# A change to a kernel

A Trainium2 kernel in raw Bass. Each change is traced through the code before it is run; then its result is given, and at the end why.

## The inputs

From the reference program:

~~~python
kernel_name = 'mk_gnn_preln_d4_gnn_r32_cd4fd2'
~~~

The reference program's inputs, by name, type and shape:

~~~text
x: float32 [3125, 64]
src: int32 [53125]
dst: int32 [53125]
edge_attr_64: float32 [53125, 64]
edge_weight: float32 [53125]
L1_gnn_W: float32 [64, 64]
L1_gnn_b: float32 [64]
L2_gnn_W_self: float32 [64, 64]
L2_gnn_W_neigh: float32 [64, 64]
L3_gnn_msg_W1: float32 [192, 128]
L3_gnn_msg_b1: float32 [128]
L3_gnn_msg_W2: float32 [128, 64]
L3_gnn_msg_b2: float32 [64]
L3_gnn_node_W1: float32 [128, 128]
L3_gnn_node_b1: float32 [128]
L3_gnn_node_W2: float32 [128, 64]
L3_gnn_node_b2: float32 [64]
L3_gnn_ln_scale: float32 [64]
L3_gnn_ln_offset: float32 [64]
~~~

## The kernel

This version passes the check below. Parts that the changes do not touch are left out, as marked.

~~~python
from contextlib import ExitStack
import concourse.bass as bass
from concourse import mybir
F32 = mybir.dt.float32
F16 = mybir.dt.float16
BF16 = mybir.dt.bfloat16
I32 = mybir.dt.int32
ALU = mybir.AluOpType
ACT = mybir.ActivationFunctionType
AX = mybir.AxisListType
N = 3125
E = 53125
D = 64
HID = 128
P = 128
NC = -(-N // P)
# ... lines 17 to 21 left out
G = 4
Q = 4
# ... lines 24 to 28 left out
W = 128
# ... lines 30 to 33 left out
PW = 20
PC = NC * PW
PS = 8
ITB = PAIRS // PS
AW = N - 1 + PW
# ... lines 39 to 42 left out
TK = T + KC
LOW = 2048.0
NOWHERE = 4000
# ... lines 46 to 51 stand in the diff
PIECES = (slice(0, 7), slice(7, 13), slice(13, 19), slice(19, NC))
BANKS = tuple(slice(4 * k, min(4 * k + 4, NC)) for k in range(ROUNDS))
THR = SUBS * NC
FILLS = 10
IT1 = 12
NB = (T - IT1 * Q * G) // (2 * PS)
T1 = IT1 * Q * G
# ... lines 59 to 61 left out
SUMS1 = Q * IT1 + PS * NB
assert NB == IT1 + 2 and NB % 2 == 0
assert PAIRS == PS * ITB and AW % 2 == 0 and AW >= WIDE and THR >= NC
GP = 125
PASS_DEG, PASS_L0, PASS_L1, PASS_L2, PASS_L3 = 0, 1, 4, 5, 6
NPASS = 7
def general_path(nc, sem, base_row, x, src, dst, edge_attr, edge_weight, w1, b1, w2s, w2n, mw1, mb1, mw2, mb2,
                 nw1, nb1, nw2, nb2, ln_scale, ln_offset, out):
    with ExitStack() as ctx:
        def sb(name, shape, dt=F32):
            return ctx.enter_context(nc.sbuf_tensor(name, shape, dt))
# ... lines 73 to 87 left out
        iota_p = sb("general_iota_p", [P, 1])
# ... lines 89 to 109 left out
        hs = sb("general_hs", [GP, NC, D])
# ... lines 111 to 126 left out
        X = sb("general_X", [P, Q, G, 2 * D])
# ... lines 128 to 135 left out
        msg = sb("general_msg", [P, 2, G, D])
        big = ctx.enter_context(nc.psum_tensor("general_big", [P, 4, 512], F32))
        seg = ctx.enter_context(nc.psum_tensor("general_seg", [P, 4, 512], F32))
# ... lines 139 to 143 left out
        gathered = [sem(f"gathered{q}") for q in range(Q)]
# ... lines 145 to 157 left out
        acc_step = sem("acc_step")
# ... lines 159 to 162 left out
        rstd_in, rstd_out = sem("rstd_in"), sem("rstd_out")
        gathers_begun = sem("gathers_begun")
        tail_loaded = sem("tail_loaded")
        ev = sem
        def on_sync(sp):
# ... lines 168 to 187 left out
            sp.dma_start(pr_table[N:N + W, :], ident[:, :]).then_inc(ev("pr_stored"), 16)
# ... lines 189 to 192 left out
            sp.dma_start(pr_table[0:N, :].rearrange("(p c) h -> p c h", c=NC), pr_sb[:, :, :]).then_inc(ev("pr_stored"), 16)
            sp.wait_ge(ev("pr_stored"), 32)
            sp.wait_ge(drel_stored, 32)
            def l3_loads(it, q, base, edges):
                sp.wait_ge(seg_done[q], 1 + PASS_L3 * IT + it)
                if edges == G * P:
                    sp.dma_start(X[:, q, :, D:2 * D],
                                 edge_attr[bass.ds(base * P, G * P), :].rearrange("(j e) d -> e j d", e=P)).then_inc(edges_loaded[q], 16)
                else:
                    whole = edges // P
                    sp.dma_start(X[:, q, 0:whole, D:2 * D],
                                 edge_attr[base * P:(base + whole) * P, :].rearrange("(j e) d -> e j d", e=P)).then_inc(tail_loaded, 16)
                    sp.wait_ge(tail_loaded, 16)
                    sp.dma_start(X[0:edges - whole * P, q, whole, D:2 * D],
                                 edge_attr[(base + whole) * P:E, :]).then_inc(edges_loaded[q], 16)
                sp.dma_start(drel_bc[:, q, :], drel_flat[bass.ds(base * P, G * P)].partition_broadcast(P)).then_inc(drel_loaded[q], 16)
# ... lines 209 to 211 left out
                for j in range(G):
                    sp.dma_start(prw[:, q, j, :], pr_table[bass.ds(nodes[j], W), :]).then_inc(prw_loaded[q], 16)
# ... lines 214 to 221 left out
        def on_gpsimd(pool):
# ... lines 223 to 226 left out
            pool.iota(iota_i[:, :], [[1, P]], base=0, channel_multiplier=0).then_inc(pool_chain, 1)
            pool.iota(iota_ip[:, :], [[1, 1]], base=0, channel_multiplier=1).then_inc(pool_chain, 1)
            pool.wait_ge(pool_chain, 3)
            pool.affine_select(out=ident[:, :], in_=ident[:, :], compare_op=ALU.not_equal, fill=1.0,
                               base=0, pattern=[[-1, P]], channel_multiplier=1).then_inc(fills, 1)
            pool.tensor_copy(iota_row[:, :], iota_i[:, :]).then_inc(fills, 1)
            pool.tensor_copy(iota_p[:, :], iota_ip[:, :]).then_inc(fills, 1)
# ... lines 234 to 236 left out
            pool.memset(X[:, :, :, :], 0.0).then_inc(fills, 1)
            def powers(k):
                pool.wait_ge(rstd_in, k)
                pool.tensor_tensor(st_b[:, :], st_a[:, :], neg_half[0:GP, :], ALU.pow).then_inc(rstd_out, 1)
            def gathers(g):
                pool.wait_ge(table_stored, 16 * (g + 1))
                with pool.Fori(0, IT) as it:
                    for q in range(Q):
                        pool.wait_ge(idx_ready[q], g * IT + it + 1)
                        pool.wait_ge(seg_done[q], 1 + (g + 1) * IT + it)
                        pool.sem_inc(gathers_begun, 1)
                        for j in range(G):
                            pool.indirect_dma_start(
                                out=X[:, q, j, 0:D], out_offset=None, in_=table,
                                in_offset=bass.IndirectOffsetOnAxis(ap=idx[:, q, j:j + 1], axis=0)).then_inc(gathered[q], 16)
# ... lines 252 to 264 left out
        def evacuate_h(act, layer):
            for k in range(ROUNDS):
                chunks = min(4, NC - 4 * k)
                act.wait_ge(ev(f"h_ps_{layer}"), k + 1)
                nc.scalar.copy(h_t[:, 4 * k:4 * k + chunks, :],
                               seg[0:D, k % 4, 0:chunks * GP].rearrange("d (c p) -> d c p", p=GP)).then_inc(ev(f"h_t_{layer}"), 1)
        def on_scalar(act):
            for free in x_t_ready + hid_ready + msg_ready:
                act.sem_inc(free, 1)
            def copy_idx(n, g, it, q):
                act.wait_ge(seg_done[q], 1 + n)
                nc.scalar.copy(idx[:, q, :], src_i[:, bass.ds(it * (Q * G) + q * G, G)]).then_inc(idx_ready[q], 1)
# ... lines 277 to 289 left out
            for k in range(ROUNDS):
                chunks = min(4, NC - 4 * k)
# ... lines 292 to 476 left out
        def on_vector(dve):
# ... lines 478 to 480 left out
            def link(op):
                links[0] += 1
                op.then_inc(dve_chain, 1)
                dve.wait_ge(dve_chain, links[0])
# ... lines 485 to 491 left out
            def normalize(dst_, src_):
# ... lines 493 to 497 left out
                dve.tensor_scalar(st_a[:, :], st_c[:, :], 1.0 / D, EPS, ALU.mult, ALU.add).then_inc(rstd_in, 1)
# ... lines 499 to 505 left out
            def edge_pass(n, weighted=False, acc=acc_t, rows=D, l3=False):
                with dve.Fori(0, IT) as it:
                    for q in range(Q):
                        base = it * (Q * G) + q * G
# ... lines 510 to 518 left out
                        if l3:
                            dve.wait_ge(drel_loaded[q], (it + 1) * 16)
                            dve.tensor_scalar(onehot_t[:, q, :], drel_bc[:, q, :], iota_p[:, 0:1], None, ALU.is_equal).then_inc(onehot_t_ready[q], 1)
                    for q in range(Q):
                        base = it * (Q * G) + q * G
                        bank = q % 2 if l3 else q
# ... lines 525 to 528 left out
                        for j in range(G):
                            dve.wait_ge(acc_step, Q * G + n * T + base + j)
                            window = acc[:, bass.ds(nodes[j], W)]
                            dve.tensor_tensor(window, window, seg[0:rows, bank, j * W:(j + 1) * W], ALU.add).then_inc(acc_step, 1)
            dve.wait_ge(ld_edges, 9 * 16)
            dve.tensor_copy(src_t[:, :, :], raw_src[:, :, :]).then_inc(ev("src_t_ready"), 1)
            dve.tensor_tensor(drel_t[:, :, :], raw_dst[:, :, :], raw_dst[:, :, 0:1].broadcast_to([P, 4, P]), ALU.subtract).then_inc(ev("drel_t_ready"), 1)
# ... lines 536 to 552 left out
            dve.tensor_copy(st_a[:, :], rdeg[:, :]).then_inc(rstd_in, 1)
# ... lines 554 to 562 left out
            dve.tensor_scalar(st_a[:, :], st_c[:, :], 1.0, None, ALU.add).then_inc(rstd_in, 1)
# ... lines 564 to 567 left out
            for g in range(3):
                clear_acc()
                dve.sem_inc(table_ready, 1)
# ... lines 571 to 582 left out
            dve.sem_inc(table_ready, 1)
# ... lines 584 to 587 left out
            for k in range(ROUNDS):
                chunks = min(4, NC - 4 * k)
                dve.wait_ge(ev("conv1_ps"), k + 1)
                dve.tensor_copy(h_t[:, 4 * k:4 * k + chunks, :],
                                seg[0:D, k % 4, 0:chunks * GP].rearrange("d (c p) -> d c p", p=GP)).then_inc(ev("conv1_t"), 1)
# ... lines 593 to 599 left out
            dve.sem_inc(table_ready, 1)
            dve.sem_inc(ev("h_L2"), 1)
# ... lines 602 to 606 left out
            dve.wait_ge(ev("neigh_out"), 1)
# ... lines 608 to 613 left out
            dve.sem_inc(table_ready, 1)
            dve.sem_inc(ev("h_L3"), 1)
# ... lines 616 to 622 left out
            dve.tensor_tensor(xs[:, :, :], xs[:, :, :], hs[:, :, :], ALU.add).then_inc(ev("out_ready"), 1)
        return {'sync': on_sync, 'gpsimd': on_gpsimd, 'scalar': on_scalar, 'tensor': on_tensor, 'vector': on_vector}
def dense_path(nc, sem, base_row, pair_row, x, src, dst, edge_attr, edge_weight, w1, b1, w2s, w2n, mw1, mb1, mw2, mb2,
               nw1, nb1, nw2, nb2, ln_scale, ln_offset, out):
    with ExitStack() as ctx:
        def sb(name, shape, dt=F32):
            return ctx.enter_context(nc.sbuf_tensor(name, shape, dt))
# ... lines 630 to 636 left out
        def carve(phase, n):
            at = carved[phase]
            carved[phase] = at + n
            assert at + n <= NC * AW // 2
            return a_words[:, at:at + n]
# ... lines 642 to 655 left out
        iota_p = sb("iota_p", [P, 1])
# ... lines 657 to 659 left out
        iota_r = sb("iota_r", [P, PC], F16)
# ... lines 661 to 695 left out
        hs = h_nb[:, :, D:2 * D]
# ... lines 697 to 716 left out
        X = carve("l3", Q * G * 2 * D).rearrange("p (q j d) -> p q j d", q=Q, j=G)
        onehot3 = carve("l3", Q * G * GW).rearrange("p (q j w) -> p q j w", q=Q, j=G)
        onehot_t = carve("l3", Q * G * P // 2)[0:RP, :].bitcast(BF16).rearrange("p (q e) -> p q e", q=Q)
        drel_bc = carve("l3", Q * G * P)[0:RP, :].rearrange("p (q e) -> p q e", q=Q)
        prw = carve("l3", Q * HID // 2)[0:RP, :].bitcast(BF16).rearrange("p (q h) -> p q h", q=Q)
        x_t = carve("l3", 2 * G * P).rearrange("p (r e) -> p r e", r=2)
        hid_t = carve("l3", 2 * G * P).rearrange("p (r e) -> p r e", r=2)
# ... lines 724 to 729 stand in the diff
        ones_bf = carve("l3", P // 2).bitcast(BF16)
        mb1_sb = carve("l3", 1)
        mw2_sb = carve("l3", D)
        mb2_bc = carve("l3", G * D)
        mb2_rest = carve("l3", G * D)
        mb2_parts = carve("l3", 3 * G * D // 2).bitcast(BF16).rearrange("p (k d) -> p k d", k=3)
        mb2_sum = carve("l3", G * D // 2).bitcast(BF16)
        nw1_ah = carve("l3", HID)
        nb1_sb = carve("l3", 1)
# ... lines 739 to 746 left out
        def carve1(n):
            at = place[0]
# ... lines 749 to 760 left out
        seg = ctx.enter_context(nc.psum_tensor("seg", [P, 4, 512], F32))
# ... lines 762 to 771 left out
        gathered = [sem(f"gathered{q}") for q in range(Q)]
# ... lines 773 to 785 left out
        acc_step = sem("acc_step")
        dve_chain = sem("dve_chain")
        pool_chain = sem("pool_chain")
        table_ready, table_stored = sem("table_ready"), sem("table_stored")
        gathers_begun = sem("gathers_begun")
        tail_loaded = sem("tail_loaded")
# ... lines 792 to 797 stand in the diff
        def per_node(v):
            return v[:, :].rearrange("p (c a) -> p c a", a=1).broadcast_to([P, NC, D])
        def load_nodes(eng, row, at, n, top):
            _, v = nc.values_load_multi_w_load_instructions(
                row[0:1, bass.ds(at, n)], engines=[eng.engine], min_val=0, max_val=top,
                skip_runtime_bounds_check_because="node or tile numbers, bounded where they were made")
# ... lines 804 to 809 left out
        def load_edges(sp):
# ... lines 811 to 820 left out
            sp.dma_start(xs[0:LASTN, NC - 1, :], x[(NC - 1) * P:N, :]).then_inc(ld_x, 16)
# ... lines 822 to 844 left out
        def on_sync(sp):
# ... lines 846 to 861 left out
            for a, b in ((mw1_se[0:D, :], mw1[0:D, :]), (mw1_se[D:2 * D, :], mw1[2 * D:3 * D, :]),
# ... lines 863 to 865 left out
                         (nb2_bc, nb2.partition_broadcast(P)),
                         (scale_bc, ln_scale.partition_broadcast(P)), (offset_bc, ln_offset.partition_broadcast(P)),
                         *((mb2_bc[:, j * D:(j + 1) * D], mb2.partition_broadcast(P)) for j in range(G))):
                sp.dma_start(a, b).then_inc(ld_l3, 16)
            for k, cols in enumerate(HALVES):
                sp.wait_ge(table_ready, k + 3)
                sp.dma_start(table_nodes[:, cols, :], hs[:, cols, :]).then_inc(table_stored, 16)
            sp.wait_ge(ev("pr_ready"), 1)
            sp.dma_start(pr_table.rearrange("(c p) h -> p c h", p=P), pr_parts.rearrange("p c k h -> p c (k h)")).then_inc(ev("pr_stored"), 16)
# ... lines 875 to 880 stand in the diff
                                 edge_attr[bass.ds(base * P, G * P), :].rearrange("(j e) d -> e j d", e=P)).then_inc(edges_loaded[q], 16)
                else:
                    whole = edges // P
                    sp.dma_start(X[:, q, 0:whole, D:2 * D],
                                 edge_attr[base * P:(base + whole) * P, :].rearrange("(j e) d -> e j d", e=P)).then_inc(tail_loaded, 16)
                    sp.wait_ge(tail_loaded, 16)
                    sp.dma_start(X[0:edges - whole * P, q, whole, D:2 * D],
                                 edge_attr[(base + whole) * P:E, :]).then_inc(edges_loaded[q], 16)
                sp.dma_start(drel_bc[:, q, :], drel_flat[bass.ds(base * P, G * P)].partition_broadcast(RP)).then_inc(drel_loaded[q], 16)
                node = load_nodes(sp, base_row, base, 1, N - 1)[0]
                sp.dma_start(prw[:, q, :], pr_table[bass.ds(node, GW), :].rearrange("r (k h) -> (r k) h", k=3)).then_inc(prw_loaded[q], 16)
# ... lines 892 to 900 left out
            sp.dma_start(out[(NC - 1) * P:N, :], xs[0:LASTN, NC - 1, :]).then_inc(ev("out_stored"), 16)
            sp.wait_ge(ev("out_stored"), 48)
        def pad_edges(pool):
# ... lines 904 to 912 left out
            pool.affine_select(out=ident[:, :], in_=ident[:, :], compare_op=ALU.not_equal, fill=1.0,
                               base=0, pattern=[[-1, P]], channel_multiplier=1).then_inc(fills, 1)
# ... lines 915 to 921 left out
        def on_gpsimd(pool):
# ... lines 923 to 927 left out
            def gathers(g, rows, slot_free):
                pool.wait_ge(table_stored, 32 * (g + 1))
                with pool.Fori(0, (IT1, IT)[g]) as it:
                    for q in range(Q):
                        pool.wait_ge(idx_ready[q], g * IT1 + it + 1)
# ... lines 933 to 938 stand in the diff
            def rows_summed(it, q):
                pool.wait_ge(seg_done[q], 1 + it)
            def rows_transposed(it, q):
# ... lines 942 to 945 left out
            pool.tensor_tensor(drel_t.rearrange("p (c e) -> p c e", e=P), dst_t.rearrange("p (c e) -> p c e", e=P),
                               group_base_f.rearrange("p (c a) -> p c a", a=1).broadcast_to([P, 4, P]),
                               ALU.subtract).then_inc(ev("drel_t_ready"), 1)
# ... lines 949 to 951 left out
            pool.tensor_tensor(total, xs[:, :, :], per_node(st_c), ALU.subtract).then_inc(ev("centred0"), 1)
# ... lines 953 to 956 left out
            pool.memset(A[:, :, N - PW:AW], 0.0).then_inc(ev("edges_cleared"), 1)
# ... lines 958 to 963 left out
            pool.sem_inc(ev("w_parts_ready"), 1)
# ... lines 965 to 967 left out
            def chunk_distance(c):
                firsts = load_nodes(pool, first_row, c * SUBS, SUBS, T)
                pool.wait_ge(hot_d_ready, c)
                for u in range(SUBS):
                    pool.tensor_tensor(rel[:, u * KS:(u + 1) * KS], dst_c[:, bass.ds(firsts[u], KS)],
                                       chunk_start[:, bass.ds(c, 1)].broadcast_to([P, KS]), ALU.subtract).then_inc(ev("rel_ready"), 1)
                pool.wait_ge(hot_d_used, c)
                for u in range(SUBS):
                    pool.tensor_copy(w_near[:, u * KS:(u + 1) * KS, :], w_parts[:, bass.ds(firsts[u], KS), :]).then_inc(ev("w_near_ready"), 1)
# ... lines 977 to 981 left out
        def steps(eng, stages):
            longest = max(lag for lag, _ in stages)
            peeled = -(-longest // Q)
            def one_step(it, s, first, last):
                for lag, f in stages:
                    if first <= s - lag < last:
                        f(it + (s - lag) // Q, (s - lag) % Q)
            for s in range(peeled * Q):
                one_step(0, s, 0, GROUPS)
            with eng.Fori(peeled, IT) as it:
                for s in range(Q):
                    one_step(it, s, -longest, Q)
            for s in range(longest):
                one_step(IT, s, -longest, 0)
        def copy_idx(it, q):
            nc.scalar.copy(idx[:, q, :], src_i[:, bass.ds(it * (Q * G) + q * G, G)]).then_inc(idx_ready[q], 1)
        def on_scalar(act):
            for free in x_t_ready + hid_ready + msg_ready:
                act.sem_inc(free, 1)
            act.sem_inc(window_kept, 4)
# ... lines 1002 to 1014 left out
            def keep_windows(it, degrees):
                bases = load_nodes(act, pair_row, it * PS, PS, N - 1)
                for k in range(PS):
# ... lines 1018 to 1021 left out
                    if degrees and k == PS - 2:
                        act.wait_ge(hot_d_used, it)
                        nc.scalar.copy(deg[:, bass.ds(it - 1, 1), :], seg[:, 0:1, 0:4]).then_inc(ev("deg_kept"), 1)
# ... lines 1025 to 1029 left out
            def copy_sums(n):
                for k in range(ROUNDS):
# ... lines 1032 to 1035 left out
                    nc.scalar.copy(sums_t[:, k % 2, 0:cols], seg[:, 2 + k % 2, 0:cols]).then_inc(ev("sums_t"), 1)
# ... lines 1037 to 1041 left out
            for k in range(ROUNDS):
                n = min(4, NC - 4 * k) * P
                act.wait_ge(ev("conv1_ps"), k + 1)
                nc.scalar.copy(acc_t[:, 4 * k * P:4 * k * P + n], seg[0:D, k % 2, 0:n]).then_inc(ev("conv1_t"), 1)
# ... lines 1046 to 1070 left out
            for q in range(Q):
                act.wait_ge(seg_done[q], 1 + IT1)
                copy_idx(0, q)
            copy_sums(3)
            for k in range(ROUNDS):
# ... lines 1076 to 1079 left out
                nc.scalar.copy(turn2_ring[:, k % 2, 0:n], seg[:, k % 2, 0:n]).then_inc(ev("h_t_L2"), 1)
            for k in range(ROUNDS):
                n = min(4, NC - 4 * k) * P
                act.wait_ge(ev("h_ps_L3"), k + 1)
                nc.scalar.copy(h_t[:, 4 * k * P:4 * k * P + n], seg[D:2 * D, k % 4, 0:n]).then_inc(ev("h_t_L3"), 1)
            def pr_cols(k):
                return slice(4 * k, min(4 * k + 4, NC))
            for k in range(ROUNDS + 1):
                if k < ROUNDS:
                    act.wait_ge(ev("pr_ps"), k + 1)
                    nc.scalar.copy(pr_parts[:, pr_cols(k), 0, :], pr_round(k)).then_inc(ev("pr_high"), 1)
                if k:
                    act.wait_ge(ev("pr_copied"), k)
                    nc.scalar.copy(pr_parts[:, pr_cols(k - 1), 1, :], pr_rest[:, pr_cols(k - 1), :]).then_inc(ev("pr_middle"), 1)
# ... lines 1094 to 1109 left out
            def message(it, q):
                r, k = q % 2, it * 2 + q // 2
                act.wait_ge(msg_done[r], k + 2)
                if q >= 2:
                    act.wait_ge(seg_done[q - 2], 2 + IT1 + it)
                else:
                    act.wait_ge(seg_done[q + 2], 1 + IT1 + it)
                nc.scalar.activation(msg[:, r, :, :], seg[:, 2 + r, 0:G * D].rearrange("p (j d) -> p j d", d=D),
                                     ACT.Relu).then_inc(msg_ready[r], 1)
            steps(act, [(0, next_idx), (3, copy_rows), (4, hidden), (5, message)])
            for k in range(ROUNDS):
# ... lines 1121 to 1124 left out
                nc.scalar.activation(y1_t[:, k % 2, 0:n], seg[:, k % 4, 0:n], ACT.Relu, bias=nb1_sb).then_inc(ev("y1_ready"), 1)
        def on_tensor(pe):
            for free in seg_done + hid_done + msg_done:
# ... lines 1128 to 1133 stand in the diff
            pe.wait_ge(fills, FILLS)
            def turn_rows0(b, t, name):
                pe.wait_ge(ev(name + "_ready"), 1)
# ... lines 1137 to 1237 left out
            def apply_block(b, buf, q):
                if q == 0:
                    pe.wait_ge(window_kept, (b + ITB) * PS + (PS + 4))
                    if not (isinstance(b, int) and b == 0):
                        pe.wait_ge(acc_step, b * 12 - 11)
# ... lines 1243 to 1247 left out
            def group_sums(it, q):
                pe.wait_ge(gathered[q], (it + 1) * (16 * G))
                pe.wait_ge(onehot_ready[q], it + 1)
                pe.wait_ge(acc_step, it * 12 + (1 + (2, 3, 8, 13)[q]))
# ... lines 1252 to 1268 left out
            pe.wait_ge(acc_step, Q + SUMS1)
# ... lines 1270 to 1300 left out
                for c in range(4 * k, min(4 * k + 4, NC)):
                    op = nc.tensor.matmul(big[:, k % 4, (c % 4) * HID:(c % 4 + 1) * HID], h_t[:, c * P:(c + 1) * P], mw1_r, start=True, stop=True)
                op.then_inc(ev("pr_ps"), 1)
# ... lines 1304 to 1312 stand in the diff
                    op = nc.tensor.transpose(big[:, r, j * P:(j + 1) * P], X[:, q, j, :], ident[:, :])
                op.then_inc(transposed[r], 1)
            def hidden_sums(it, q):
# ... lines 1316 to 1322 left out
            def message_sums(it, q):
# ... lines 1324 to 1326 left out
                nc.tensor.matmul(seg[:, 2 + r, 0:G * D], ones_bf[:, :], mb2_sum, start=True, stop=True)
                for j in range(G):
                    op = nc.tensor.matmul(seg[:, 2 + r, j * D:(j + 1) * D], hid_t[:, r, j * P:(j + 1) * P],
                                          mw2_sb, start=False, stop=True, skip_group_check=True)
                op.then_inc(msg_done[r], 1)
            def window_sums(it, q):
                r, k = q % 2, it * 2 + q // 2
                pe.wait_ge(msg_ready[r], k + 2)
# ... lines 1335 to 1344 stand in the diff
                    n = min(4, NC - 4 * k) * P
                    cols = slice(4 * k * P, 4 * k * P + n)
                    if k >= 4:
                        pe.wait_ge(ev("y1_ready"), k - 3)
                    nc.tensor.matmul(seg[:, k % 4, 0:n], nw1_ah, acc_mem[:, cols], start=True, stop=True).then_inc(ev("y1_ps"), 1)
                if k >= 1:
                    pe.wait_ge(ev("y1_ready"), k)
                    for c in range(4 * k - 4, min(4 * k, NC)):
                        op = nc.tensor.matmul(big_nodes[:, c, :], y1_t[:, (k - 1) % 2, (c % 4) * P:(c % 4 + 1) * P], nw2_sb,
                                              start=True, stop=True)
# ... lines 1355 to 1360 stand in the diff
                op.then_inc(dve_chain, 1)
                dve.wait_ge(dve_chain, links[0])
            def per_feature(v):
                return v.rearrange("p (a d) -> p a d", a=1).broadcast_to([P, NC, D])
            def invsqrt(root=st_b[:, :], square=st_a[:, :], step=st_d[:, :]):
                guess = root.bitcast(I32)
                link(dve.tensor_scalar(guess, square.bitcast(I32), 1, None, ALU.logical_shift_right))
                link(dve.tensor_scalar(guess, guess, -1.0, float(0x5f3759df), ALU.mult, ALU.add))
# ... lines 1369 to 1380 left out
            def split3(value, parts, rest):
# ... lines 1382 to 1385 left out
                link(dve.tensor_copy(parts(2), rest))
            def one_hots(n, onehot, weighted, it, q):
                dve.wait_ge(seg_done[q], it + (1 + n * IT1))
                for j in range(G):
                    t = it * (Q * G) + (q * G + j)
                    if weighted:
                        op = dve.tensor_scalar(onehot[:, q, j, :], iota_r[:, 0:GW], drel[:, bass.ds(t, 1)], wcol[:, bass.ds(t, 1)],
                                               ALU.is_equal, ALU.mult)
# ... lines 1394 to 1405 stand in the diff
                dve.wait_ge(window_built, it * PS + (5 + 4 * h))
                same_as(lanes1, key_l[:, tiles], P, 8).then_inc(ev("lanes_plain"), 1)
                dve.wait_ge(ev("lanes_plain"), b * 2 + (h + 1))
                for m, part in enumerate((mantissa_hi, mantissa_lo)):
                    op = dve.tensor_tensor(hot_l1[:, h, m, :, :], lanes1,
                                           part[:, tiles].rearrange("p (a k) -> p a k", a=1).broadcast_to([P, P, 8]), ALU.mult)
# ... lines 1412 to 1421 left out
            def add_pairs(b, buf, half, steps_done):
                nodes = load_nodes(dve, pair_row, b * PS + (T1 // 2 + 4 * half), 4, N - 1)
                dve.wait_ge(ev("applied"), b + 1)
                for i in range(4):
                    k = 4 * half + i
                    dve.wait_ge(acc_step, steps_done + i)
                    window = acc_t[:, bass.ds(nodes[i], PW)]
                    dve.tensor_tensor(window, window, seg[0:D, 2 + buf, k * PW:(k + 1) * PW], ALU.add).then_inc(acc_step, 1)
            def block_step(b, buf, hots, rows, sums, added):
                for q in range(Q):
# ... lines 1432 to 1434 left out
                        weighted_hots(b, q)
                    if rows:
                        one_hots(0, onehot1, True, b - 2, q)
# ... lines 1438 to 1446 stand in the diff
                dve.tensor_scalar(onehot_t[:, q, :], drel_bc[:, q, :], row_of[0:RP, 0:1], None, ALU.is_equal).then_inc(onehot_t_ready[q], 1)
            dve.wait_ge(ld_edges, 13 * 16)
# ... lines 1449 to 1452 left out
            def per_tile(v):
                return v.rearrange("p (c a) -> p c a", a=1).broadcast_to([P, 4, P])
            dve.tensor_scalar(src_lo, raw_src, P - 1, None, ALU.bitwise_and).then_inc(ev("src_lo_ready"), 1)
            link(dve.tensor_scalar(src_hi, raw_src, 7, None, ALU.logical_shift_right))
            link(dve.scalar_tensor_tensor(key_rest, src_hi, float(PW), raw_dst, ALU.mult, ALU.add))
            dve.tensor_tensor(rows_of(key_r_t), rows_of(key_rest), per_tile(pair_base), ALU.subtract).then_inc(ev("key_r_t_ready"), 1)
            dve.wait_ge(ev("key_r_t_ready"), 1)
            link(dve.tensor_tensor(rows_of(key_rest), rows_of(raw_dst), per_tile(next_base), ALU.not_equal))
            dve.scalar_tensor_tensor(key_b_t, key_rest, float(NO_KEY), src_hi, ALU.mult, ALU.add).then_inc(ev("key_b_t_ready"), 1)
# ... lines 1462 to 1474 left out
            dve.sem_inc(ev("keys_ready"), 1)
            dve.wait_ge(ev("counts_ps"), 1)
            link(dve.tensor_scalar(first_row[:, :], banks[7][0:1, P:P + THR], 1.0, 0.0, ALU.subtract, ALU.max))
            dve.sem_inc(ev("ranges_ready"), 1)
# ... lines 1479 to 1481 left out
            def window_hots(it, degrees):
                for h in range(2):
                    dve.wait_ge(window_built, it * PS + (5 + 4 * h))
                    same_as(hot_l[:, h, :, :], key_l[:, bass.ds(it * (2 * PS) + 8 * h, 8)], P, 8)
                    same_as(hot_b[:, h, :, :], key_b[:, bass.ds(it * PS + 4 * h, 4)], NC, 4).then_inc(lanes_ready, 1)
                    for k in range(4 * h, 4 * h + 4):
# ... lines 1488 to 1492 left out
                        if degrees and k == 2:
                            dve.wait_ge(ev("rel_ready"), it * SUBS)
                            dve.wait_ge(hot_d_used, it - 1)
                            dve.tensor_tensor(hot_d, rel.rearrange("p (a k) -> p a k", a=1).broadcast_to([P, SUB, KD]),
                                              iota_d.rearrange("p v u k -> p v (u k)"), ALU.is_equal).then_inc(hot_d_ready, 1)
# ... lines 1498 to 1500 left out
            dve.sem_inc(ev("variances0"), 1)
# ... lines 1502 to 1520 left out
            for cols in PIECES:
                link(dve.scalar_tensor_tensor(cur[:, cols, :], total[:, cols, :], 0.0, per_node(st_b)[:, cols, :], ALU.max, ALU.mult))
                split_features(0, cur[:, cols, :], hop[:, cols, :], cols)
                dve.sem_inc(ev("parts_ready"), 1)
# ... lines 1525 to 1537 left out
            for n in range(3):
                for k in range(ROUNDS):
# ... lines 1540 to 1542 left out
                    sums = round_nodes(n, k)[rows, 0:wide, :]
# ... lines 1544 to 1546 left out
                    if n < 2:
                        parts = x_parts[(n + 1) % 2]
                        link(dve.tensor_tensor(cur[rows, cols, :], sums, per_node(dinv0sq)[rows, cols, :], ALU.mult))
                        dve.sem_inc(ev("sums_read"), 1)
# ... lines 1551 to 1553 left out
                        dve.sem_inc(ev("parts_ready"), 1)
                    else:
                        dve.sem_inc(ev("sums_read"), 1)
# ... lines 1557 to 1564 left out
            dve.sem_inc(ev("conv1_in"), 1)
# ... lines 1566 to 1594 left out
            for cols in PIECES:
                link(dve.scalar_tensor_tensor(hs[:, cols, :], hs[:, cols, :], 0.0, per_node(st_b)[:, cols, :], ALU.max, ALU.mult))
                split_features(0, hs[:, cols, :], cur[:, cols, :], cols)
                dve.sem_inc(ev("parts_ready"), 1)
            link(dve.memset(nb[:, NC - 1, :], 0.0))
            for k in range(ROUNDS):
# ... lines 1601 to 1605 left out
                dve.sem_inc(ev("sums_read"), 1)
            dve.sem_inc(ev("nb_ready"), 1)
            dve.sem_inc(ev("adjacency_over"), 1)
            link(dve.memset(X[:, Q - 1, :, :], 0.0))
            for m, cols in enumerate(bank_cols):
                dve.wait_ge(ev("turn2_used"), min(2 * m + 2, ROUNDS))
                link(dve.tensor_tensor(xs[:, cols, :], xs[:, cols, :], big_nodes[:, cols, :], ALU.add))
                centre(hs, xs[:, :, :], cur[:, :, :], cols)
            invsqrt()
            for cols in HALVES:
                dve.scalar_tensor_tensor(hs[:, cols, :], hs[:, cols, :], 0.0, per_node(st_b)[:, cols, :],
                                         ALU.max, ALU.mult).then_inc(table_ready, 1)
# ... lines 1618 to 1623 stand in the diff
                    dve.wait_ge(ev("pr_high"), k + 1)
                    dve.tensor_tensor(pr_rest[:, cols, :], pr_round(k), pr_parts[:, cols, 0, :], ALU.subtract).then_inc(ev("pr_copied"), 1)
                if k:
                    cols = slice(4 * k - 4, min(4 * k, NC))
                    dve.wait_ge(ev("pr_middle"), k)
                    link(dve.tensor_tensor(pr_parts[:, cols, 2, :], pr_rest[:, cols, :], pr_parts[:, cols, 1, :], ALU.subtract))
            dve.sem_inc(ev("pr_ready"), 1)
            dve.wait_ge(ld_l3, 15 * 16)
            split3(mb2_bc, lambda k: mb2_parts[:, k, :], mb2_rest)
            link(dve.memset(mb2_sum, 0.0))
            link(dve.memset(ones_bf, 1.0))
# ... lines 1635 to 1641 stand in the diff
                dve.wait_ge(ev("y1_used"), min(2 * m + 2, ROUNDS))
                link(dve.tensor_tensor(nb[:, cols, :], big_nodes[:, cols, :], per_feature(nb2_bc)[:, cols, :], ALU.add))
                centre(cur[:, :, :], nb, scratch, cols)
                link(dve.tensor_tensor(cur[:, cols, :], cur[:, cols, :], per_feature(scale_bc)[:, cols, :], ALU.mult))
            invsqrt()
            for cols in HALVES:
# ... lines 1648 to 1654 stand in the diff
        sems = {}
        def sem(name):
            if name not in sems:
                sems[name] = ctx.enter_context(nc.semaphore(name))
            return sems[name]
        base_row = ctx.enter_context(nc.sbuf_tensor("base_row", [1, T + G], I32))
        pair_row = ctx.enter_context(nc.sbuf_tensor("pair_row", [1, PAIRS], I32))
        crowded = ctx.enter_context(nc.sbuf_tensor("crowded", [1, 1], I32))
# ... lines 1663 to 1666 left out
        general = general_path(nc, lambda name: sem(SHARED.get(name, name)), base_row[:, :], *args)
# ... lines 1668 to 1710 left out
        def _(dve):
            dve.memset(base_row[:, T:T + G], N - 1).then_inc(base_steps, 1)
            dve.memset(same[:, :, :], 0.0).then_inc(base_steps, 1)
            dve.wait_ge(base_loaded, 32)
            dve.tensor_scalar(tile_block[:, :], base_row[:, 0:T], 5, None, ALU.logical_shift_right).then_inc(base_steps, 1)
            dve.wait_ge(base_steps, 3)
            dve.tensor_copy(pair_row[:, :], base_row[:, 0:T:2]).then_inc(base_steps, 1)
            dve.tensor_tensor(same[:, 0, 0:PAIRS], base_row[:, 2:T + 2:2], base_row[:, 0:T:2], ALU.subtract).then_inc(base_steps, 1)
            dve.tensor_copy(same[:, 0, PAIRS:PAIRS + 1], base_row[:, 0:1]).then_inc(base_steps, 1)
            dve.tensor_tensor(same[:, 1, 0:PAIRS - 1], base_row[:, 1:T - 1:2], base_row[:, 2:T:2], ALU.is_equal).then_inc(base_steps, 1)
            dve.tensor_tensor(same[:, 2, 0:T - KS + 1], tile_block[:, 0:T - KS + 1], tile_block[:, KS - 1:T], ALU.is_equal).then_inc(base_steps, 1)
            dve.tensor_tensor(same[:, 3, :], base_row[:, G:T + G], base_row[:, 0:T], ALU.subtract).then_inc(base_steps, 1)
            dve.wait_ge(base_steps, 9)
            dve.tensor_scalar(same[:, 0, :], same[:, 0, :], PW - 0.5, None, ALU.is_gt).then_inc(base_steps, 1)
            dve.tensor_scalar(same[:, 3, :], same[:, 3, :], GW - 0.5, None, ALU.is_gt).then_inc(base_steps, 1)
            dve.wait_ge(base_steps, 11)
            dve.tensor_reduce(crowded[:, :], same[:, :, :].rearrange("a k t -> a (k t)"), AX.X, ALU.max).then_inc(crowded_ready, 1)
# ... lines 1728 to 1747 left out
    for i, (shape, dtype) in enumerate(_OUTS):
# ... lines 1749 to 1754 left out
~~~

## The check

Each version is built for the chip and then run in the instruction-level simulator with its race detector on. The run must end, and the outputs must be finite and agree with the reference within bounds. A version can fail by a data race, a semaphore race, a deadlock, NaN or inf, wrong values, a read of memory that it has not written, or a refusal by the build. The simulator fills memory that was never written with NaN and refuses most reads of bytes that still belong to an earlier tile.

## Change 1, to the kernel above

~~~diff
--- before.py
+++ after.py
@@ -46,6 +46,10 @@
 NO_KEY = 512
 GW = 42
 RP = 3 * GW
+SPAN = 4 * P
+HIGH = -(-N // SPAN)
+MADE = (1, 3)
+SCALE = 1024.0
 GROUPS = T // G
 EARLY = 3 * 4 * P + 12
 HALVES = (slice(0, 12), slice(12, NC))
@@ -724,6 +728,14 @@
         msg = carve("l3", 2 * G * D).rearrange("p (r j d) -> p r j d", r=2, j=G)
         pr_parts = carve("l3", NC * 3 * HID // 2).bitcast(BF16).rearrange("p (c k h) -> p c k h", k=3, h=HID)
         pr_rest = carve("l3", NC * HID).rearrange("p (c h) -> p c h", h=HID)
+        h_parts = carve("l3", 4 * HIGH * D).bitcast(F16).rearrange("p (k m f) -> p k m f", k=2, m=4)
+        keys = carve("l3", 2 * P).bitcast(I32).rearrange("p (u e) -> p u e", u=2)
+        keys_low = carve("l3", 2 * P).bitcast(I32).rearrange("p (u e) -> p u e", u=2)
+        keys_high = carve("l3", 2 * P).bitcast(I32).rearrange("p (u e) -> p u e", u=2)
+        hot_low = carve("l3", 4 * P).bitcast(F16).rearrange("p (u m e) -> p u m e", u=2, m=4)
+        hot_high = carve("l3", P).bitcast(F16)[0:HIGH, :].rearrange("p (u e) -> p u e", u=2)
+        others = carve("l3", HIGH * D // 2).bitcast(F16)[0:HIGH, :]
+        iota_4 = carve("l3", 4)
         y1_t = carve("l3", 2 * 4 * P).rearrange("p (r e) -> p r e", r=2)
         mw1_se = carve("l3", HID)
         mw1_r = carve("l3", HID)[D:2 * D, :]
@@ -792,6 +804,9 @@
         ev = sem
         def round_nodes(n, k):
             return big[:, (n * ROUNDS + k) % 4, 0:4 * D].rearrange("p (c d) -> p c d", d=D)
+        made = seg[:, 1, 0:HIGH * D]
+        keys_loaded = [sem(f"keys_loaded{u}") for u in range(2)]
+        senders_ready, rows_made, rows_chosen = sem("senders_ready"), sem("rows_made"), sem("rows_chosen")
         def pr_round(k):
             chunks = min(4, NC - 4 * k)
             return big[:, k % 4, 0:chunks * HID].rearrange("p (c h) -> p c h", h=HID)
@@ -875,6 +890,11 @@
             sp.wait_ge(ev("pr_stored"), 16)
             sp.wait_ge(drel_stored, 32)
             def l3_loads(it, q, base, edges):
+                if q in MADE:
+                    u = q // 2
+                    sp.wait_ge(senders_ready, it * 2 + (u + 1))
+                    tile = src[bass.ds(base * P + 2 * P, P)]
+                    sp.dma_start(keys[:, u, :], tile.partition_broadcast(P)).then_inc(keys_loaded[u], 16)
                 sp.wait_ge(hid_done[q % 2], 1 + 2 * it + q // 2)
                 if edges == G * P:
                     sp.dma_start(X[:, q, :, D:2 * D],
@@ -933,6 +953,8 @@
                         slot_free(it, q)
                         pool.sem_inc(gathers_begun, 1)
                         for j in range(G):
+                            if g == 1 and q in MADE and j == 2:
+                                continue
                             pool.indirect_dma_start(
                                 out=rows[:, q, j, 0:D], out_offset=None, in_=table,
                                 in_offset=bass.IndirectOffsetOnAxis(ap=idx[:, q, j:j + 1], axis=0)).then_inc(gathered[q], 16)
@@ -1128,6 +1150,7 @@
                 pe.sem_inc(free, 1)
             for free in hid_done:
                 pe.sem_inc(free, 1)
+            pe.sem_inc(rows_made, 2)
             pe.sem_inc(window_built, PS)
             for free in transposed:
                 pe.sem_inc(free, 2)
@@ -1304,9 +1327,26 @@
             pe.wait_ge(ev("pr_copied"), ROUNDS)
             pe.wait_ge(ld_l3, 15 * 16)
             pe.wait_ge(ev("mb2_ready"), 1)
+            def make_rows(it, q):
+                if q not in MADE:
+                    return
+                u = q // 2
+                pe.wait_ge(senders_ready, it * 2 + (u + 3))
+                pe.wait_ge(rows_chosen, it * 2 + (u + 1))
+                nc.tensor.matmul(made, hot_high[:, u, :], others, start=True, stop=False)
+                for m in (1, 2, 3, 0):
+                    n = (HIGH - 1 if m else HIGH) * D
+                    for k in range(2):
+                        op = nc.tensor.matmul(made[:, 0:n], hot_low[:, u, m, :], h_parts[:, k, m, 0:n],
+                                              start=False, stop=(m == 0 and k == 1))
+                op.then_inc(rows_made, 1)
             def turn_rows(it, q):
                 r, k = q % 2, it * 2 + q // 2
-                pe.wait_ge(gathered[q], (it + (IT1 + 1)) * (16 * G))
+                if q in MADE:
+                    pe.wait_ge(gathered[q], it * (16 * G - 16) + (16 * G * IT1 + 16 * G - 16))
+                    pe.wait_ge(rows_chosen, it * 2 + (q // 2 + 2))
+                else:
+                    pe.wait_ge(gathered[q], (it + (IT1 + 1)) * (16 * G))
                 pe.wait_ge(edges_loaded[q], (it + 1) * 16)
                 pe.wait_ge(x_t_ready[r], k + 1)
                 for j in range(G):
@@ -1335,10 +1375,11 @@
                 pe.wait_ge(onehot_ready[q], it + (IT1 + 1))
                 pe.wait_ge(acc_step, it * Q + (Q + SUMS1 + q - 1))
                 for j in range(G):
-                    op = nc.tensor.matmul(seg[0:D, r, 0:GW], msg[:, r, j, :], onehot3[:, q, j, :],
+                    op = nc.tensor.matmul(seg[0:D, 0, r * D:r * D + GW], msg[:, r, j, :], onehot3[:, q, j, :],
                                           start=(j == 0), stop=(j == G - 1))
                 op.then_inc(seg_done[q], 1)
-            steps(pe, [(0, turn_rows), (1, hidden_sums), (2, message_sums), (3, window_sums)])
+            pe.wait_ge(ev("h_parts_ready"), 1)
+            steps(pe, [(0, make_rows), (1, turn_rows), (2, hidden_sums), (3, message_sums), (4, window_sums)])
             pe.wait_ge(acc_step, Q + SUMS1 + GROUPS)
             for k in range(ROUNDS + 1):
                 if k < ROUNDS:
@@ -1355,6 +1396,8 @@
                     op.then_inc(ev("y1_used"), 1)
         def on_vector(dve):
             dve.sem_inc(acc_step, Q)
+            dve.sem_inc(senders_ready, 2)
+            dve.sem_inc(rows_chosen, 1)
             links = [0]
             def link(op):
                 links[0] += 1
@@ -1394,12 +1437,12 @@
                     else:
                         op = dve.tensor_scalar(onehot[:, q, j, :], iota_r[:, 0:GW], drel[:, bass.ds(t, 1)], None, ALU.is_equal)
                 op.then_inc(onehot_ready[q], 1)
-            def add_window(n, bank, it, q, steps_done):
+            def add_window(n, sums, it, q, steps_done):
                 node = load_nodes(dve, base_row, it * (Q * G) + q * G, 1, N - 1)[0]
                 dve.wait_ge(seg_done[q], it + (2 + n * IT1))
                 dve.wait_ge(acc_step, steps_done)
                 window = acc_t[:, bass.ds(node, GW)]
-                dve.tensor_tensor(window, window, seg[0:D, bank, 0:GW], ALU.add).then_inc(acc_step, 1)
+                dve.tensor_tensor(window, window, sums, ALU.add).then_inc(acc_step, 1)
             def weighted_lanes(b, h):
                 it = b + ITB
                 tiles = bass.ds(b * (2 * PS) + (T1 + 8 * h), 8)
@@ -1438,9 +1481,28 @@
                     at = b * 12 - 23 + (0, 1, 2, 7)[q]
                     if sums(q):
                         group = (b - 2, q - 3) if q == 3 else (b - 3, q + 1)
-                        add_window(0, group[1] % 2, group[0], group[1], at)
+                        add_window(0, seg[0:D, group[1] % 2, 0:GW], group[0], group[1], at)
                     if added and q >= 2:
                         add_pairs(b - 2, buf, q - 2, at + (1 if hots or q == 2 else 0))
+            def senders(it, q):
+                if q % 2:
+                    return
+                u = q // 2
+                dve.wait_ge(keys_loaded[u], (it + 1) * 16)
+                dve.tensor_scalar(keys_low[:, u, :], keys[:, u, :], SPAN - 1, None, ALU.bitwise_and).then_inc(ev("keys_split"), 1)
+                dve.tensor_scalar(keys_high[0:HIGH, u, :], keys[0:HIGH, u, :], 9, None, ALU.logical_shift_right).then_inc(ev("keys_split"), 1)
+                dve.wait_ge(ev("keys_split"), it * 4 + (2 * u + 2))
+                dve.wait_ge(rows_made, it * 2 + (u + 1))
+                for m in range(4):
+                    dve.tensor_scalar(hot_low[:, u, m, :], keys_low[:, u, :], iota_4[:, m:m + 1], 1.0 / SCALE, ALU.is_equal, ALU.mult)
+                dve.tensor_scalar(hot_high[:, u, :], keys_high[0:HIGH, u, :], iota_p[0:HIGH, 0:1], None, ALU.is_equal).then_inc(senders_ready, 1)
+            def choose_rows(it, q):
+                if q not in MADE:
+                    return
+                u = q // 2
+                dve.wait_ge(rows_made, it * 2 + (u + 3))
+                dve.wait_ge(transposed[q % 2], 1 + 2 * it + q // 2)
+                dve.tensor_reduce(X[:, q, 2, 0:D], made.rearrange("p (s f) -> p f s", f=D), AX.X, ALU.max).then_inc(rows_chosen, 1)
             def receivers(it, q):
                 dve.wait_ge(hid_done[q % 2], 1 + 2 * it + q // 2)
                 dve.wait_ge(drel_loaded[q], (it + 1) * 16)
@@ -1618,6 +1680,19 @@
             dve.wait_ge(table_ready, 4)
             dve.sem_inc(ev("h_L3"), 1)
             link(dve.memset(acc_t, 0.0))
+            for first, chunks in ((0, 4 * (HIGH - 1)), (4 * (HIGH - 1), NC - 4 * (HIGH - 1))):
+                low = min(4, chunks)
+                value = hs[:, first:first + chunks, :].rearrange("p (s m) f -> p m s f", m=low)
+                high, rest = (h_parts[:, k, 0:low, first // 4 * D:(first // 4 + chunks // low) * D].rearrange("p m (s f) -> p m s f", f=D)
+                              for k in range(2))
+                link(dve.tensor_scalar(high, value, SCALE, None, ALU.mult))
+                link(dve.scalar_tensor_tensor(rest, value, SCALE, high, ALU.mult, ALU.subtract))
+            for m in range(4):
+                link(dve.tensor_scalar(iota_4[:, m:m + 1], iota_p[:, :], float(m * P), None, ALU.add))
+            link(dve.tensor_scalar(others.rearrange("p (s f) -> p s f", f=D),
+                                   iota_r[0:HIGH, 0:HIGH].rearrange("p (s a) -> p s a", a=1).broadcast_to([HIGH, HIGH, D]),
+                                   iota_p[0:HIGH, 0:1], -16.0, ALU.not_equal, ALU.mult))
+            dve.sem_inc(ev("h_parts_ready"), 1)
             for k in range(ROUNDS + 1):
                 if k < ROUNDS:
                     cols = slice(4 * k, min(4 * k + 4, NC))
@@ -1635,7 +1710,7 @@
             for k in range(3):
                 link(dve.tensor_copy(mb2_sum[32 * k:32 * k + 1, :], mb2_parts[32 * k:32 * k + 1, k, :]))
             dve.sem_inc(ev("mb2_ready"), 1)
-            steps(dve, [(0, receivers), (0, lambda it, q: one_hots(1, onehot3, False, it, q)), (4, lambda it, q: add_window(1, q % 2, it, q, it * Q + (Q + SUMS1 + q)))])
+            steps(dve, [(0, senders), (0, receivers), (0, lambda it, q: one_hots(1, onehot3, False, it, q)), (2, choose_rows), (5, lambda it, q: add_window(1, seg[0:D, 0, (q % 2) * D:(q % 2) * D + GW], it, q, it * Q + (Q + SUMS1 + q)))])
             link(dve.tensor_tensor(xs[:, :, :], xs[:, :, :], hs, ALU.add))
             link(dve.tensor_tensor(xs[:, :, :], xs[:, :, :], per_feature(offset_bc), ALU.add))
             for m, cols in enumerate(bank_cols):
@@ -1648,7 +1723,9 @@
                 link(dve.tensor_tensor(cur[:, cols, :], cur[:, cols, :], per_node(st_b)[:, cols, :], ALU.mult))
                 dve.tensor_tensor(xs[:, cols, :], xs[:, cols, :], cur[:, cols, :], ALU.add).then_inc(ev("out_ready"), 1)
         return {'load_edges': load_edges, 'load_bases': load_bases, 'pad_edges': pad_edges, 'early_done': early_done, 'sync': on_sync, 'gpsimd': on_gpsimd, 'scalar': on_scalar, 'tensor': on_tensor, 'vector': on_vector}
-SHARED = {"ow_ready0": "pr_high", "ow_ready1": "pr_middle"}
+SHARED = {"ow_ready0": "pr_high", "ow_ready1": "pr_middle", "ow_ready2": "keys_loaded0", "ow_ready3": "keys_loaded1",
+          "rstd_in": "senders_ready", "rstd_out": "rows_made", "self_out": "rows_chosen", "self_kept": "keys_split",
+          "neigh_out": "h_parts_ready"}
 def build(nc, *args):
     dst = args[2]
     with ExitStack() as ctx:
~~~

### Trace

1. The hunks in order.
 - Constants: SPAN 512, HIGH 7, MADE (1, 3), SCALE 1024.
 - Carves in "l3": h_parts, keys, keys_low, keys_high, hot_low, hot_high, others, iota_4.
 - `made` = seg bank 1, columns 0:448, plus new semaphores.
 - Sync: a key load for q = 1, 3.
 - Pool: the j == 2 gather is skipped for those q when g == 1.
 - PE: rows_made starts at 2; make_rows is added; turn_rows has new waits; window_sums moves from bank r to bank 0, columns r*64; lags become 0..4.
 - DVE: senders_ready starts at 2 and rows_chosen at 1; add_window takes an operand; senders and choose_rows are added; h_parts, iota_4 and others are filled; add_window lag goes from 4 to 5.
 - SHARED: more names shared with the general path.

2. Shapes and space. h_parts has 4*7*64 = 1792 words, giving 3584 F16 = 2*4*448. hot_low has 512 words = 2*4*128 F16. hot_high has 128 words = 2*128 F16. others has 224 words = 448 F16. The growth is 1792+768+512+128+224+4 = 3428 words. The printed carves come to about 22600 words against NC*AW//2 = 39300. `made` is 448 fp32, inside one 512-column bank.

3. Are the rows numerically right? Chunk c = 4s+m holds node 512s+128m+p. hot_low is 1/1024 where the low key equals 128m+p, and h_parts is 1024*h as a high part and a rest. `others` gives -16 in every block except s = high and 0 there. hs is max(., 0) times an inverse root, normalized over 64 features, so below 8. The wrong blocks stay below -8 and the maximum takes the right one. 1024*8 = 8192 fits F16, and two F16 parts carry about 22 bits. The values are sound.

4. Is h_parts read unwritten? The second fill has first 24, chunks 1, low 1, and writes m = 0 at columns 384:448. For m = 1, 2, 3, n = 6*64 = 384; only m = 0 reads 448. Both fills precede `h_parts_ready`, on which PE waits before its steps. All read bytes are written.

5. Accumulation in `made`: the start=True matmul covers all 448 columns, the subsets add, and the last matmul (m = 0, k = 1) covers 448 with stop=True. The order (1, 2, 3, 0) keeps the group whole. Operands are F16 against F16, with K = 7 and K = 128.

6. Key load. T = 416, IT = 26. Last group: base 412, tile 414 covers edges 52992..53119, below 53125. Sync waits for senders_ready 2it+u+1: at it=0 that is 1 and 2, met by the initial 2; at it=1, u=0 it is 3, met by senders(0,0). One DMA at a time is in flight per keys_loaded[u].

7. gathered counts. Phase g = 0 gives 64*12 = 768 per q, then 48 per trip. The wait is 48*it + 768 + 48: 816 at it=0, 864 at it=1, 2016 at it=25. These match. The ACT next_idx waits lie in left-out lines, so nothing is concluded from them.

8. rows_made starts at 2 and make(it,u) brings it to 2it+u+3, the value choose_rows awaits. rows_chosen starts at 1 and choose brings it to 2it+u+2, which turn_rows awaits; make awaits 2it+u+1, the previous choice. Bank 1 therefore never has PE writing during a DVE read of `made`. hot_low is rewritten after rows_made 2it+u+1, when the previous make with that u is done.

9. Does DVE cycle with PE and sync? hid_done is raised twice at the start, so the sync wait 1+2it+q//2 for group s needs hidden(s-4), in PE step s-2. The turn_rows(s-3) there needs choose_rows(s-3), in DVE step s-1. senders(s) in DVE step s needs the keys of sync group s+1, whose preceding wait is that hidden(s-4). Every edge points backwards; no cycle.

10. choose_rows overwrites X[:, q, 2, 0:64]. transposed starts at 2, so the wait 1+s//2 is met once group s-4 is transposed. The slot is free.

11. Bank 0 now holds both window slots. Let g = 4it+q and B = Q+SUMS1. window_sums(g) waits for acc_step B+g-1, which add_window(g-2) reaches. Thus add_window(g-1), reading bank 0 partitions 0..63, is not covered by acc_step while PE writes bank 0 for g. With banks r = 0, 1 that distance was enough. Does another wait cover it?

12. window_sums(g) is in PE step g+4, after turn_rows(g+3). add_window(g-1) is in DVE step g+4, after choose_rows(g+2).
 - g even, say 4: turn_rows(7) waits for choose_rows(7), in DVE step 9, behind add_window(3) in step 8. VectorE is a strict FIFO queue, so this one is ordered.
 - g odd, say 5: turn_rows(8) has q = 0 and waits only for gathers, edges and x_t. make_rows(9) waits for senders(8) in DVE step 8 and for choose_rows(7) in DVE step 9, which is issued before add_window(4) in that same step. turn_rows(7) needs the same choose_rows(7). None lies after add_window(4).

13. Remaining paths for g = 5: onehot_ready(5) is from DVE step 5 and onehot_t_ready(7) from step 7. msg_ready(5) comes from ACT, which waits for seg_done(3), a PE event. The printed key-load waits concern older senders. Nothing printed puts add_window(4)'s read of seg[0:64, 0, 0:42] before window_sums(5)'s write of seg[0:64, 0, 64:106]. The columns differ, but the Trainium skill's PSUM page states that a TensorE write and a VectorE read in one bank and quadrant collide whatever the columns, so the guard must be by bank. The gap recurs for every odd g, including 103.

14. Forecast: values, counts and space close. The one open access is the shared bank 0 between window_sums(g) and add_window(g-1) for odd g. No wait excludes it. A PSUM bank conflict reported as a data race is the most likely first failure.

Verdict before the run: it fails with a data race (chance of passing: 42 in 100).

### Result

The version was refused by the build.

~~~text
AssertionError: scalar_tensor_tensor: in0 lowers to [[3200, 128], [128, 4], [512, 6], [1, 64]], which has 3 free dimensions of more than one element; the compiler back end takes at most two besides the partition dimension (contiguous dimensions merge: slice or rearrange the operand so that they do, or issue one scalar_tensor_tensor per outer index) (the compiler back end: "ScalarTensorTensor instruction requires 2D or 3D inputs")
  line 1828, in kernel: build(nc, *args)
  line 1787, in build: @block.vector
  line 1809, in _: dense["vector"](dve)
  line 1689, in on_vector: link(dve.scalar_tensor_tensor(rest, value, SCALE, high, ALU.mult, ALU.subtract))
~~~

## Trying a fix

The message stops at `scalar_tensor_tensor(rest, value, ...)`. In the first fill, with `low` 4, `hs` strides give m 128 by 4, s 512 by 6, f 1 by 64: three unmergeable free dimensions, where two are allowed. The added line set this off; one instruction per m leaves two. The build refusal also hides two order faults, closed in the same patch. `one_hots(4)` waits for `window_sums(0)`, behind `turn_rows(3)`, which waits for `choose_rows(3)`, issued after `one_hots(4)`: a cycle. The choice needs lag 1, before the one-hots. In the last groups nothing keeps `window_sums(g)` off bank 0 while `add_window(g-1)` reads it; lag 4 and a count one higher do. That wait with lag 5 would close a cycle through `one_hots(g+4)`.

~~~diff
--- before.py
+++ after.py
@@ -1374,5 +1374,5 @@
                 pe.wait_ge(msg_ready[r], k + 2)
                 pe.wait_ge(onehot_ready[q], it + (IT1 + 1))
-                pe.wait_ge(acc_step, it * Q + (Q + SUMS1 + q - 1))
+                pe.wait_ge(acc_step, it * Q + (Q + SUMS1 + q))
                 for j in range(G):
                     op = nc.tensor.matmul(seg[0:D, 0, r * D:r * D + GW], msg[:, r, j, :], onehot3[:, q, j, :],
@@ -1687,5 +1687,6 @@
                               for k in range(2))
                 link(dve.tensor_scalar(high, value, SCALE, None, ALU.mult))
-                link(dve.scalar_tensor_tensor(rest, value, SCALE, high, ALU.mult, ALU.subtract))
+                for m in range(low):
+                    link(dve.scalar_tensor_tensor(rest[:, m, :, :], value[:, m, :, :], SCALE, high[:, m, :, :], ALU.mult, ALU.subtract))
             for m in range(4):
                 link(dve.tensor_scalar(iota_4[:, m:m + 1], iota_p[:, :], float(m * P), None, ALU.add))
@@ -1711,5 +1712,5 @@
                 link(dve.tensor_copy(mb2_sum[32 * k:32 * k + 1, :], mb2_parts[32 * k:32 * k + 1, k, :]))
             dve.sem_inc(ev("mb2_ready"), 1)
-            steps(dve, [(0, senders), (0, receivers), (0, lambda it, q: one_hots(1, onehot3, False, it, q)), (2, choose_rows), (5, lambda it, q: add_window(1, seg[0:D, 0, (q % 2) * D:(q % 2) * D + GW], it, q, it * Q + (Q + SUMS1 + q)))])
+            steps(dve, [(0, senders), (0, receivers), (1, choose_rows), (0, lambda it, q: one_hots(1, onehot3, False, it, q)), (4, lambda it, q: add_window(1, seg[0:D, 0, (q % 2) * D:(q % 2) * D + GW], it, q, it * Q + (Q + SUMS1 + q)))])
             link(dve.tensor_tensor(xs[:, :, :], xs[:, :, :], hs, ALU.add))
             link(dve.tensor_tensor(xs[:, :, :], xs[:, :, :], per_feature(offset_bc), ALU.add))
~~~

Each subtraction now has free dimensions 6 by 64, and the last fill has 1 by 64. DVE step s chooses group s-1 from PE step s-1 before it waits for window s-4. `add_window(g-1)` falls in DVE step g+3, so the raised PE wait points backwards. No space total changes. The remaining risk is the left-out `next_idx` wait, which may count the skipped gathers, and any further operand rule of the build. Passing is somewhat more likely than not. Chance of passing: 60 in 100.

The patched version passed the check.

The patched version passed the check; it was not run on a chip. The patch cures the refusal: the two subtractions become five, one for each m of each fill, and they compute the same values. The changes of lag, stage order and wait count were recounted only; no run tested them alone. They give up the lag of two steps for the choice, the lag of 5 for `add_window`, and the overlap of `window_sums(g)` with `add_window(g-1)`. The forecast's doubt about `next_idx` was a guess at left-out lines.

## Why change 1 failed

The deciding rule comes from the message: this instruction takes at most two free dimensions of more than one element, counted after merging. The printed `scalar_tensor_tensor` calls on node rows that stood before the change slice chunks in plain order, so they kept chunk and feature only. The `tensor_scalar` one line earlier takes the same `value` and was accepted.

The code, not a run, gives a second rule: an engine that issues in order must not wait for an event that itself needs a later instruction of that engine.

On a chip. The build refuses this version, so no program exists and nothing reaches a chip.

The trace in hindsight. Step 2 checked sizes only, and step 4 opened the fill loop for unwritten bytes. Neither wrote out the lowered pattern of `value`, so a valid shape was taken to be legal for any VectorE instruction.

Step 9 followed the key loads and left out `one_hots`, which waits on `seg_done`. Its "no cycle" does not survive a recount: `turn_rows(3)`, `choose_rows(3)`, `one_hots(4)` and `window_sums(0)` wait in a ring.

The same omission overstates steps 11 to 13. `one_hots(9)` waits for `window_sums(5)` and stands before `add_window(4)`, so that read comes after the write. The gap does not recur for every odd g. By the printed lines it is open only near the end, at g = 101, 102 and 103, where no later one-hots are left to order the two. Step 12 is also false for the even g = 102: there is no `turn_rows(105)` or `choose_rows(105)` to order that pair, so step 14 is wrong to limit the gap to odd g. No run showed either fault. The forecast ranked a bank conflict first without testing whether every new operand builds.

To carry over. When a change adds a `scalar_tensor_tensor`, write each operand as step and count pairs, merge only what is contiguous, and check that at most two free dimensions of more than one element remain. Do this before tracing synchronisation, because a build refusal comes first. When stage lags change, recount every wait of each stage in the step, the untouched ones too.
